# A change to a kernel

A Trainium2 kernel in raw Bass. Each change is traced through the code before it is run; then its result is given, and at the end why.

## The inputs

From the reference program:

~~~python
kernel_name = 'mk_prb_d1_jaxref_r8_591e25'
~~~

The reference program's inputs, by name, type and shape:

~~~text
L0_attn_x: float32 [8, 256, 128]
L0_attn_WQ: float32 [16, 8, 128]
L0_attn_WK: float32 [16, 8, 128]
L0_attn_WV: float32 [16, 8, 128]
L0_attn_WO: float32 [128, 128]
L0_attn_gamma: float32 [128]
L0_attn_beta: float32 [128]
L0_ffn_expert_tokens: float32 [8, 128]
L0_ffn_W1: float32 [8, 128, 512]
L0_ffn_b1: float32 [8, 512]
L0_ffn_W2: float32 [8, 512, 512]
L0_ffn_b2: float32 [8, 512]
L0_ffn_W3: float32 [8, 512, 128]
L0_ffn_b3: float32 [8, 128]
~~~

## The kernel

This version passes the check below. Parts that the changes do not touch are left out, as marked.

~~~python
import numpy as np
import concourse.bass as bass
from concourse import mybir
F32 = mybir.dt.float32
F32R = mybir.dt.float32r
BF16 = mybir.dt.bfloat16
I32 = mybir.dt.int32
U32 = mybir.dt.uint32
ALU = mybir.AluOpType
ACT = mybir.ActivationFunctionType
AX = mybir.AxisListType
NTOK, D, HID, NEXP = 2048, 128, 512, 8
NTT = NTOK // 128
NB, SEQ, NHEAD = 8, 256, 16
NT = 39
NTP = 40
LATE = 3
C_ID, C_MASK, C_BLK, C_CEN, C_AVG = 0, 128, 256, 384, 512
C_TAB = 640
C_HM = 1664
C_P, C_PM = 1668, 1669
C_IT = 1670
C_K = 1710
C_L = 1726
C_REP = 1790
C_N = 2302
B_IO, B_TRI, B_ONE, B_LM = 0, 128, 256, 384
B_N = 448
def constants():
    c = np.zeros((128, C_N), np.float32)
    p = np.arange(128)
    c[:, C_ID:C_ID + 128] = np.eye(128)
    c[:, C_MASK:C_MASK + 128] = p[None, :] >= p[:, None]
    same = (p[:, None] // 8) == (p[None, :] // 8)
    c[:, C_BLK:C_BLK + 128] = same
    c[:, C_CEN:C_CEN + 128] = np.eye(128) - same / 8.0
    c[:, C_AVG:C_AVG + 128] = same / 8.0
    ex = np.arange(0, 8, 2, dtype=np.float32) / np.float32(8)
    angle = np.power(np.float32(10.0), np.float32(-4.0) * ex).astype(np.float32)
    pos = np.arange(SEQ, dtype=np.float32)
    ang = (pos[None, :] * angle[(p % 8) // 2][:, None]).astype(np.float32).astype(np.float64)
    sgn = np.where(p % 2 == 0, -1.0, 1.0)[:, None]
    g = (1.0 - 2.0 ** (-5.0 - (p // 8)))[:, None]
    up, down = g ** pos[None, :], g ** -pos[None, :].astype(np.float64)
    for n, t in enumerate((np.cos(ang) * up, np.sin(ang) * sgn * up, np.cos(ang) * down, np.sin(ang) * sgn * down)):
        c[:, C_TAB + 256 * n:C_TAB + 256 * (n + 1)] = t
    for m in range(4):
        c[:, C_HM + m] = ((p // 8) % 4) == m
    c[:, C_P] = p
    c[:, C_PM] = p % 32
    c[:, C_IT:C_IT + NTP] = np.arange(NTP)
    c[:, C_K:C_K + 16] = 128 * np.arange(16)
    e = np.arange(8)
    c[:, C_L:C_L + 64] = (e[None, :] < e[:, None]).reshape(1, 64)
    m, part, u = p // 32, (p // 8) % 4, p % 8
    for n, use in enumerate((part < 2, part >= 2, part % 2 == 0, part % 2 == 1)):
        c[:, C_REP + 128 * n:C_REP + 128 * (n + 1)] = ((p[:, None] % 32) == (8 * m + u)[None, :]) & use[None, :]
    b = np.zeros((128, B_N), np.float32)
    b[:, B_IO:B_IO + 128] = p[None, :]
    b[:, B_TRI:B_TRI + 128] = p[:, None] < p[None, :]
    b[:, B_ONE:B_ONE + 128] = 1
    b[:, B_LM:B_LM + 64] = (e[None, :] < e[:, None]).reshape(1, 64)
    return c, b
class Queue:
    def __init__(self, sem):
        self.sem, self.n, self.ops = sem, 0, []
    def __call__(self, fn, *needs, sig=True):
        self.ops.append((fn, [x for x in needs if x is not None], sig))
        if sig:
            self.n += 1
            return (self.sem, self.n)
    def dma(self, fn, done, *needs):
        self.ops.append((fn, [x for x in needs if x is not None], done.sem))
        done.n += 16
        return (done.sem, done.n)
    def emit(self, eng):
        seen = {}
        for fn, needs, sig in self.ops:
            for sem, value in needs:
                if seen.get(sem.name, 0) < value:
                    eng.wait_ge(sem, value)
                    seen[sem.name] = value
            ins = fn()
            if sig is True:
                ins.then_inc(self.sem, 1)
            elif sig is not False:
                ins.then_inc(sig, 16)
class DmaSem:
    def __init__(self, sem):
        self.sem, self.n = sem, 0
def moe_retention_kernel(nc, x, wqkv, wvo, gb, etokT, w1, w2, w3, b1t, b23, cf, cb, out):
    def at(name, cols, dt, off, parts=128):
        return nc.alloc_sbuf_tensor_at(name, [parts, cols], dt, offset=off)
    R0 = 16512
# ... lines 95 to 102 left out
    b2s = at("b2s", 8 * 512, F32, B2O)
    b3s = at("b3s", 8 * 128, F32, B3O)
    o = F0
    ident = at("ident", 128, F32, o); o += 512
# ... lines 107 to 110 left out
    b1s = at("b1s", 32, F32, o); o += 128
# ... lines 112 to 121 left out
    ys = [at(f"ys{i}", 128, F32, o + 512 * i) for i in range(2)]; o += 1024
    assert o <= 229368
    o = G0
    cs = at("cs", 512, F32, o); o += 2048
    small = at("small", C_REP - C_HM, F32, o); o += 512
    cbs = at("cbs", B_N, BF16, o); o += 896
    wq = at("wq", 512, F32, o); o += 2048
    wv = at("wv", 256, F32, o); o += 1024
    gbt = at("gbt", 2, F32, o); o += 32
    et = at("et", 8, F32, o); o += 32
    xr = at("xr", 256, F32, o); o += 1024
    vs = at("vs", 128, F32, o); o += 512
    rt = at("rt", 256, F32, o); o += 1024
    sq = at("sq", 256, F32, o); o += 1024
    rs = at("rs", 256, F32, o); o += 1024
    rn = at("rn", 256, F32, o); o += 1024
    ob = [at(f"ob{i}", 256, F32, o) for i in range(1)] * 2; o += 1024
    qr = [at("qr0", 256, F32, o), at("qr1", 256, F32, o + 1024)]; o += 2048
    kr = [at("kr0", 256, F32, o), at("kr1", 256, F32, o + 1024)]; o += 2048
    st = at("st", 96, F32, o); o += 384
    mv = at("mv", 32, F32, o); o += 128
    rstd = at("rstd", 16, F32, o); o += 64
    eps = at("eps", 1, F32, o); o += 32
    assert o <= 229368, o
    A0 = W2H + 40960
    B0 = W2L + 40960
    C0, D0, E0 = W1O + 10240, B2O, W3O + 10240
    o = A0
    oh = [at(f"oh{i}", 128, BF16, o + 256 * i) for i in range(8)]; o += 2048
# ... lines 151 to 153 left out
    sc = at("sc", 128, F32, A0 + 1024)
    s0 = at("s0", 128, F32, A0 + 1536)
    msk = at("msk", 128, BF16, A0 + 2048)
    ne = at("ne", 8, F32, A0 + 2304)
# ... lines 158 to 165 left out
    tbh = at("tbh", 2 * NTP, F32, o); o += 320
    tbg = at("tbg", NTP, F32, o); o += 160
    tbe = at("tbe", NTP, F32, o - 480 - 256)
    assert o <= A0 + 4096
    xnt = at("xnt", 2048, F32, A0 + 4096)
    pt = [at(f"pt{i}", 512, F32, A0 + 12288 + 2048 * i) for i in range(6)]
    qx = at("qx", 4096, F32R, B0)
    xn = at("xn", 2048, F32, B0)
    kst = [at(f"kst{i}", 1024, F32R, B0 + 16384 + 4096 * i) for i in range(2)]
    gt = at("gt", 1024, BF16, B0 + 20480)
    eq = at("eq", 1024, BF16, B0 + 22528)
    vm = [at(f"vm{i}", 640, F32, C0 + 2560 * i) for i in range(2)]
    kt = at("kt", 128, F32, C0 + 5120)
    smt = at("smt", 128, F32, C0 + 5632)
    tab = at("tab", 1024, F32, D0)
    qh = at("qh", 256, F32R, D0 + 4096)
    ql = at("ql", 256, F32R, D0 + 5120)
    tmp = at("tmp", 512, F32, E0)
    repf = at("repf", 512, F32, A0 + 12288 + 10240)
    repm = at("repm", 512, F32R, E0 + 2048)
    kh = at("kh", 256, F32R, E0 + 4096)
    kl = at("kl", 256, F32R, E0 + 5120)
    ps = [nc.alloc_psum_tensor(f"ps{i}", [128, 512], F32) for i in range(8)]
    xnd = nc.dram_tensor("xnd", (NTOK, D), F32, kind="Internal").ap()
    cmask, cblk, ccen, cavg = (cs[:, 128 * i:128 * i + 128] for i in range(4))
    hm = lambda m: small[:, m:m + 1]
    pcol = small[:, C_P - C_HM:C_P - C_HM + 1]
    iot = small[:, C_IT - C_HM:C_IT - C_HM + NTP]
    k128 = small[:, C_K - C_HM:C_K - C_HM + 16]
    lm8 = small[:, C_L - C_HM:C_L - C_HM + 64]
    b_io, b_tri, b_one = (cbs[:, 128 * i:128 * i + 128] for i in range(3))
    b_lm = cbs[:, B_LM:B_LM + 64]
    S = lambda name: nc.alloc_semaphore(name)
    pe, act, dve, pool, sp = (Queue(S(f"q_{n}")) for n in ("pe", "act", "dve", "pool", "sp"))
    d_const, d_x, d_xn = DmaSem(S("d_const")), DmaSem(S("d_x")), DmaSem(S("d_xn"))
    d_bias, d_w13, d_b2 = DmaSem(S("d_bias")), DmaSem(S("d_w13")), DmaSem(S("d_b2"))
# ... lines 202 to 205 left out
    V, A, G, T = nc.vector, nc.scalar, nc.gpsimd, nc.tensor
# ... lines 207 to 209 left out
    e_x = []
    for i in range(4):
        e_x.append(sp.dma(lambda i=i: nc.sync.dma_start(xv[:, 4 * i:4 * i + 4, :], xt[:, 4 * i:4 * i + 4, :]), d_x4[i]))
    for dst_, src_ in ((ident[:], cf[:, 0:128]), (cs[:], cf[:, 128:640]), (small[:], cf[:, C_HM:C_REP]),
                       (tmp[:, 0:B_N], cb), (et[:], etokT), (wq[:], wqkv), (wv[:], wvo), (gbt[:], gb),
                       (tab[:], cf[:, C_TAB:C_TAB + 1024]), (repf[:], cf[:, C_REP:C_N])):
        e_c = act.dma(lambda a=dst_, b=src_: nc.scalar.dma_start(a, b), d_const)
    for c in range(2):
        e_vz = pool(lambda c=c: G.memset(vm[c][:], 0.0))
    act.dma(lambda: nc.scalar.dma_start(b1s[:], b1t), d_bias)
    e_b = act.dma(lambda: nc.scalar.dma_start(b3s[:], b23[:, 4096:5120].partition_broadcast(128)), d_bias)
    def load13(es, *needs):
        act.dma(lambda: nc.scalar.dma_start(w1s[:].rearrange("p (e k) -> p e k", e=8)[:, es],
                                            w1[es].rearrange("e p k -> p e k")), d_w13, *needs)
        return act.dma(lambda: nc.scalar.dma_start(
            w3s[:].rearrange("p (e c k) -> p e c k", e=8, c=4)[:, es].rearrange("p e c k -> p (e c) k"),
            w3[es].rearrange("e (c p) k -> p (e c) k", p=128)), d_w13, *needs)
# ... lines 227 to 233 left out
    staged = [0]
    w_done = {}
    EARLY = 4 * (8 - LATE)
    def stage(after=()):
        i = staged[0]
        staged[0] += 1
        src, hi, lo = pieces[i]
        b = i % 4
        ld = sp.dma(lambda: nc.sync.dma_start(stg[b][:], src), d_stg[b], last_lo[b])
        h = act(lambda: A.copy(hi, stg[b][:]), ld, *after)
        w_done["h"] = h
        if i >= EARLY and i % 3:
            last_lo[b] = dve(lambda: V.tensor_tensor(lo, stg[b][:], hi, ALU.subtract), h)
            w_done["v"] = last_lo[b]
        else:
            last_lo[b] = pool(lambda: G.tensor_tensor(lo, stg[b][:], hi, ALU.subtract), h)
            w_done["p"] = last_lo[b]
# ... lines 251 to 259 left out
    for t in range(16):
        e_xn.append(dve(lambda t=t: V.tensor_scalar(xn[:, 128 * t:128 * t + 128], xn[:, 128 * t:128 * t + 128],
                                                  mv[:, 2 * t:2 * t + 1], rstd[:, t:t + 1], ALU.subtract, ALU.mult), e))
    e_cb = dve(lambda: V.tensor_copy(cbs[:], tmp[:, 0:B_N]), e_c)
    e_rep = dve(lambda: V.tensor_copy(repm[:], repf[:]), e_c)
    e_st = sp.dma(lambda: nc.sync.dma_start(xnd.rearrange("(t p) d -> p t d", p=128), xv), d_xn, e_xn[15])
    e_xt = []
    for g in range(4):
        for t in range(4 * g, 4 * g + 4):
            e = e_tr = pe(lambda t=t, g=g: T.transpose(ps[g][:, 128 * (t % 4):128 * (t % 4) + 128],
                                                xn[:, 128 * t:128 * t + 128], ident[:]), e_xn[t], e_c)
        e_xt.append(act(lambda g=g: A.copy(xnt[:, 512 * g:512 * g + 512], ps[g][:]), e))
        for t in range(4 * g, 4 * g + 4):
            e_sc = pe(lambda t=t: T.matmul(ps[5][:, 8 * t:8 * t + 8], xnt[:, 128 * t:128 * t + 128], et[:],
                                           start=True, stop=True), e_xt[g])
    e_qz = pool(lambda: G.memset(qx[:].bitcast(F32), 0.0), e_st, e_tr)
    dve(lambda: V.tensor_scalar(b3s[:], b3s[:], 0.5, None, ALU.mult), e_b)
    state = {}
    r3 = lambda ap, a, b: ap.rearrange("p (a b) -> p a b", a=a, b=b)
    def dispatch():
        def step(fn, *needs):
            state["e"] = dve(fn, state.get("e"), *needs)
        scv = r3(sc[:], 16, 8)
        s_oth = scv.unsqueeze(2).to_broadcast([128, 16, 8, 8])
        s_own = scv.unsqueeze(3).to_broadcast([128, 16, 8, 8])
        four = lambda a: a.rearrange("p (t e f) -> p t e f", t=16, e=8)
        step(lambda: V.tensor_copy(sc[:], ps[5][:, 0:128]), e_sc, e_st)
        step(lambda: V.tensor_tensor(four(gt[:]), s_oth, s_own, ALU.is_gt))
        yield
        step(lambda: V.tensor_tensor(four(eq[:]), s_oth, s_own, ALU.is_equal))
# ... lines 290 to 295 left out
        R["gt"] = state["e"]
        step(lambda: V.tensor_scalar(msk[:], s0[:], 2.0, None, ALU.is_lt))
        e_m = state["e"]
        mv3 = r3(msk[:], 16, 8)
        pe(lambda: T.matmul(ps[5][:, 0:128], b_tri, msk[:], start=True, stop=False, skip_group_check=True), e_m, sig=False)
        for t in range(16):
            e_p = pe(lambda t=t: T.matmul(
                r3(ps[5][:, 8 * (t + 1):136], 16 - t, 8), b_one,
                mv3[:, t:t + 1, :].to_broadcast([128, 16 - t, 8]), start=False, stop=(t == 15), skip_group_check=True))
        yield
        step(lambda: V.tensor_copy(ne[:], ps[5][:, 128:136]), e_p)
        step(lambda: V.tensor_tensor(r3(cm[:], 8, 16), ne[:].unsqueeze(2).to_broadcast([128, 8, 16]),
                                     k128.unsqueeze(1).to_broadcast([128, 8, 16]), ALU.is_gt))
        step(lambda: V.tensor_reduce(ce[:], r3(cm[:], 8, 16), AX.X, ALU.add))
        step(lambda: V.tensor_tensor(r3(cm[:, 0:64], 8, 8), ce[:].unsqueeze(1).to_broadcast([128, 8, 8]),
                                     r3(lm8, 8, 8), ALU.mult))
        step(lambda: V.tensor_reduce(be[:], r3(cm[:, 0:64], 8, 8), AX.X, ALU.add))
        step(lambda: V.scalar_tensor_tensor(r3(s0[:], 16, 8), be[:].unsqueeze(1).to_broadcast([128, 16, 8]), 128.0,
                                            r3(ps[5][:, 0:128], 16, 8), ALU.mult, ALU.add))
        yield
        step(lambda: V.scalar_tensor_tensor(s1[:], s0[:], 1.0, msk[:], ALU.add, ALU.mult))
        step(lambda: V.tensor_reduce(dst[:, 0:16], r3(s1[:], 16, 8), AX.X, ALU.max))
        step(lambda: V.tensor_scalar(dst[:, 0:16], dst[:, 0:16], -1.0, None, ALU.add))
        step(lambda: V.scalar_tensor_tensor(s1[:], s0[:], -8192.0, msk[:], ALU.add, ALU.mult))
# ... lines 320 to 331 left out
        e0, used = state["e"], None
        bt3 = bt[:].rearrange("p (i k c) -> p i k c", i=8, k=2)
        for j in range(4):
# ... lines 335 to 342 left out
            for i in range(8 * j, 8 * j + 8):
                e = dve(lambda i=i: V.tensor_scalar(oh[i % 8][:], b_io, dpf[:, i:i + 1], None, ALU.is_equal), used)
            yield
            for i in range(8 * j, 8 * j + 8):
                used = pe(lambda i=i: T.matmul(r3(ps[5][:, 0:2 * NTP], 2, NTP), oh[i % 8][:], bt3[:, i % 8],
                                               start=(i == 0), stop=(i == 31)), e)
        state["e"] = e
        step(lambda: V.tensor_copy(tbh[:], ps[5][:, 0:2 * NTP]), used)
        step(lambda: V.tensor_scalar(tbg[:], tbh[:, 0:NTP], -1.0, 0.0, ALU.add, ALU.max))
        step(lambda: V.scalar_tensor_tensor(tbg[:], tbg[:], 128.0, tbh[:, NTP:2 * NTP], ALU.mult, ALU.add))
        step(lambda: V.tensor_copy(gidx[:], tbg[:]))
        step(lambda: V.tensor_scalar(tbe[:], tbh[:, 0:NTP], 0.0, 4096.0, ALU.is_equal, ALU.mult))
# ... lines 355 to 357 left out
    disp = dispatch()
    ov = out.rearrange("(b c p) d -> b p c d", p=128, c=2)
    xrv = x.rearrange("(b c p) d -> b p c d", p=128, c=2)
    mm = lambda o_, l, r, s=True, p=True: T.matmul(o_, l, r, start=s, stop=p, skip_group_check=True)
    R = {}
    d_ob = DmaSem(S("d_ob"))
    tabv = {0: tab[:, 0:512], 1: tab[:, 512:1024]}
    def proj(b, n):
        xs = xnt[:, 256 * b:256 * b + 256]
        for k in range(2):
            e = pe(lambda k=k: mm(ps[n][:, 256 * k:256 * k + 256], wq[:, 256 * n + 128 * k:256 * n + 128 * k + 128], xs),
                   R.get(("qx", n, b - 1)), e_xt[b // 2], e_c)
        dstb = (qr, kr)[n][b % 2]
        hi, lo = ((qh, ql), (kh, kl))[n]
        e = dve(lambda: V.tensor_tensor(tmp[:], ps[n][:], tabv[n], ALU.mult), e, e_cb, R.get("tmp"))
        R["tmp"] = R["rot", n, b] = dve(lambda: V.tensor_tensor(dstb[:], tmp[:, 0:256], tmp[:, 256:512], ALU.add), e,
                                        R.get(("cross", b - 2)), R.get(("kt", b - 2)))
        e = act(lambda: A.copy(hi[:], dstb[:]), R["tmp"], R.get(("rep", n, b - 1)))
        R["lo", n, b] = pool(lambda: G.tensor_tensor(lo[:], dstb[:], hi[:], ALU.subtract), e, R.get(("rep", n, b - 1)))
    def stack(b, n):
        hi, lo = ((qh, ql), (kh, kl))[n]
        for g in range(4):
            rows, cols = slice(32 * g, 32 * g + 32), slice(256 * (g // 2), 256 * (g // 2) + 256)
            for k, (src, s_) in enumerate(((hi, True), (lo, False))):
                w = repm[rows, 256 * n + 128 * k:256 * n + 128 * k + 128]
                R["rep", n, b] = pe(lambda g=g, src=src, s_=s_, w=w, rows=rows, cols=cols: mm(
                    ps[g % 2][:, cols], w, src[rows, :], s_, not s_), R["lo", n, b],
                    R["repg", n, g - 2, b] if g > 1 else None, R["rot", 0, b], R["rot", 1, b],
                    R.get(("stk", 1, b)) if n == 0 else None, R.get(("stkv", b)) if n == 0 else None, e_rep)
            R["repg", n, g, b] = R["rep", n, b]
    def unstack_k(b):
        for i in range(2):
            R["stk", 1, b] = act(lambda i=i: A.copy(
                kst[b % 2][:].rearrange("p (j i c) -> p j i c", j=2, i=2)[:, :, i, :], r3(ps[i][:], 2, 256)),
                                 R["repg", 1, 2 + i, b], R.get(("sc", b - 2)), R.get("gt"))
    def unstack_q(b):
        qv = qx[:].rearrange("p (j i m c) -> p j i m c", j=2, i=2, m=4)
        for i, eng, copy in ((0, act, A.copy), (1, dve, V.tensor_copy)):
            for m in range(4):
                rows = slice(32 * m, 32 * m + 32)
                e = eng(lambda i=i, m=m, rows=rows, copy=copy: copy(
                    qv[rows, :, i, m, :], r3(ps[i][rows, :], 2, 256)),
                    R["repg", 0, 2 + i, b], R.get(("sc", b - 1)), e_qz)
            R["qx", i, b] = e
        R["stk", 0, b] = R["qx", 0, b]
        R["stkd", b] = R["qx", 1, b]
    def projv(b):
        for c in range(2):
            e = pe(lambda c=c: mm(ps[2][:, 128 * c:128 * c + 128],
                                  xnt[:, 256 * b + 128 * c:256 * b + 128 * c + 128], wv[:, 0:128]),
                   R.get(("smt", b - 1)))
        for c in range(2):
            R["vm", b] = act(lambda c=c: A.copy(
                vm[c][:].rearrange("p (g m u) -> p g m u", g=4, m=4)[:, :, :, 0:8],
                ps[2][:, 128 * c:128 * c + 128].rearrange("p (g m u) -> p g m u", g=4, m=4)),
                e, R.get(("av", b - 1)), e_vz)
        R["vs", b] = act(lambda: A.copy(vs[:], ps[2][:, 0:128]), e, R.get(("s", b - 1)))
    def ktrans(b):
        e = pe(lambda: T.transpose(ps[2][:, 256:384], kr[b % 2][:, 0:128], ident[:]), R["rot", 1, b], R["vs", b])
        R["kt", b] = act(lambda: A.copy(kt[:], ps[2][:, 256:384]), e, R.get(("s", b - 1)))
    def smat(b):
        R["s", b] = pe(lambda: mm(ps[2][:, 384:512], kt[:], vs[:]), R["kt", b])
        R["smt", b] = dve(lambda: V.tensor_tensor(smt[:], ps[2][:, 384:512], cblk, ALU.mult), R["s", b],
                          R.get(("cross", b - 1)))
    def score(b, i):
        c, g = divmod(i, 4)
        n = 8 * b + i
        bank, p = 3 + n % 2, pt[n % 6]
        qv = qx[:].rearrange("p (g m c i) -> p g m c i", g=4, m=4, c=2)
        R["sc", b] = pe(lambda: mm(r3(ps[bank][:], 4, 128), kst[b % 2][:, 256 * g + 128 * c:256 * g + 128 * c + 128],
                                   qv[:, g, :, c, :]),
                        R["qx", g % 2, b], R["stk", 1, b], R.get(("evac", n - 2)))
        if g == 3 or i == 2:
            e = R["evac", n] = act(lambda: A.copy(p[:], ps[bank][:]), R["sc", b], R.get(("avn", n - 6)), e_rep)
            R["p", n] = pool(lambda: G.affine_select(out=r3(p[:], 4, 128), in_=r3(p[:], 4, 128),
                                                     compare_op=ALU.is_ge, fill=0.0, base=0,
                                                     pattern=[[0, 4], [1, 128]], channel_multiplier=-1), e)
        else:
            R["p", n] = R["evac", n] = dve(lambda: V.tensor_tensor(
                r3(p[:], 4, 128), r3(ps[bank][:], 4, 128), cmask.unsqueeze(1).to_broadcast([128, 4, 128]), ALU.mult),
                R["sc", b], R.get(("avn", n - 6)), e_rep)
    def cross(b):
        R["cross", b] = pe(lambda: mm(ps[6][:, 128:256], smt[:], qr[b % 2][:, 128:256], True, False), R["smt", b],
                           R.get(("rt", b - 1)))
    def av(b, c):
        for m in range(4):
            for g in range(4):
                n = 8 * b + 4 * c + g
                e = pe(lambda m=m, g=g, n=n: mm(ps[6][32 * g:32 * g + 32, 128 * c:128 * c + 128],
                                                vm[c][:, 160 * g + 32 * m:160 * g + 32 * m + 32],
                                                pt[n % 6][:, 128 * m:128 * m + 128], c == 0 and m == 0, m == 3),
                       R["p", n], R["vm", b], R.get(("rt", b - 1)))
                R["avn", n] = R["av", b] = e
    def evac(b):
        R["rt", b] = act(lambda: A.copy(rt[:], ps[6][:, 0:256]), R["av", b], R.get(("cen", b - 1)))
    def centre(b):
        R["cen", b] = pe(lambda: mm(ps[7][:, 0:256], ccen, rt[:]), R["rt", b], R.get(("base", b - 1)))
        R["sq", b] = act(lambda: A.activation(sq[:], ps[7][:, 0:256], ACT.Square), R["cen", b], R.get(("var", b - 1)))
    def var(b):
        R["var", b] = pe(lambda: mm(ps[7][:, 256:512], cavg, sq[:]), R["sq", b])
        e = act(lambda: A.activation(rs[:], ps[7][:, 256:512], ACT.Sqrt, bias=eps[:]), R["var", b], R.get(("rn", b - 1)))
        e = dve(lambda: V.reciprocal(rs[:], rs[:]), e)
        e = dve(lambda: V.tensor_tensor(rn[:], ps[7][:, 0:256], rs[:], ALU.mult), e, R.get(("y", b - 1)))
        R["rn", b] = dve(lambda: V.tensor_scalar(rn[:], rn[:], gbt[:, 0:1], gbt[:, 1:2], ALU.mult, ALU.add), e)
    def wout(b):
        ld = sp.dma(lambda: nc.sync.dma_start(xr[:].rearrange("p (c d) -> p c d", c=2), xrv[b]), d_xr, R.get(("base", b - 1)))
        for c in range(2):
            R["y", b] = pe(lambda c=c: mm(ps[7][:, 256 + 128 * c:384 + 128 * c], rn[:, 128 * c:128 * c + 128],
                                          wv[:, 128:256]), R["rn", b])
        R["base", b] = dve(lambda: V.tensor_tensor(ob[0][:], ps[7][:, 256:512], xr[:], ALU.add), R["y", b], ld,
                           R.get(("ost", b - 1)))
        R["ost", b] = act.dma(lambda: nc.scalar.dma_start(ov[b], ob[0][:].rearrange("p (c d) -> p c d", c=2)),
                              d_ob, R["base", b])
    proj(0, 1)
    proj(0, 0)
    stack(0, 1)
    unstack_k(0)
    stack(0, 0)
    unstack_q(0)
    projv(0)
    for b in range(NB):
        more = b + 1 < NB
        score(b, 0)
        score(b, 1)
        if more:
            proj(b + 1, 1)
        for _ in range(0 if b else 4):
            next(disp)
        score(b, 2)
        if b:
            centre(b - 1)
        ktrans(b)
        score(b, 3)
        if more:
            proj(b + 1, 0)
        smat(b)
        if b:
            var(b - 1)
        if staged[0] < EARLY:
            stage()
        score(b, 4)
        av(b, 0)
        score(b, 5)
        if more:
            stack(b + 1, 1)
            unstack_k(b + 1)
        if staged[0] < EARLY:
            stage()
        score(b, 6)
        cross(b)
        if b:
            wout(b - 1)
        score(b, 7)
        if more:
            stack(b + 1, 0)
            unstack_q(b + 1)
        av(b, 1)
        evac(b)
        if more:
            projv(b + 1)
        for _ in range(2):
            if staged[0] < EARLY:
                stage()
        next(disp, None)
        next(disp, None)
    for _ in disp:
        pass
    late = [R["av", NB - 1], R["sc", NB - 1], R["cross", NB - 1], R["p", 8 * NB - 1], state["e"]]
    e_b2 = act.dma(lambda: nc.scalar.dma_start(b2s[:], b23[:, 0:4096].partition_broadcast(128)), d_b2, *late)
    stage(late)
    centre(NB - 1)
    stage(late)
    var(NB - 1)
    stage(late)
    wout(NB - 1)
    while staged[0] < 32:
        stage(late)
    attn_end = [R["y", NB - 1], R["base", NB - 1], R["rn", NB - 1], R["ost", NB - 1], R["p", 8 * NB - 1], state["e"]]
    e_w13b = load13(slice(8 - LATE, 8), *late)
    weights = [w_done["v"], w_done["p"], e_b2]
    X = {}
    regs, vregs = {}, {}
    def gather(t):
        X["g", t] = pool.dma(lambda: nc.gpsimd.indirect_dma_start(
            xg[t % 4][:], None, xnd, bass.IndirectOffsetOnAxis(ap=gidx[:, t:t + 1], axis=0)),
            d_g[t % 4], X.get(("xT", t - 4)), state["e"], e_st, *attn_end, *(weights if t == 2 else []))
    def xtrans(t):
        X["xT", t] = pe(lambda: T.transpose(ps[5][:, 0:128], xg[t % 4][:], ident[:]), X["g", t], X.get(("x", t - 1)))
        X["x", t] = act(lambda: A.copy(xf[t % 2][:], ps[5][:, 0:128]), X["xT", t], X.get(("L1", t - 2)))
    def loadreg(t):
        regs[t] = nc.tensor.value_load(exi[0:1, t:t + 1], min_val=0, max_val=7)
    def fetch(t):
        def copy():
            vregs[t] = nc.vector.value_load(exi[0:1, t:t + 1], min_val=0, max_val=7)
            return V.tensor_copy(w1c[:], w1s[:, bass.ds(vregs[t] * 512, 512)])
        X["w1", t] = dve(copy, X.get(("L1", t - 1)), e_w13b, state["e"], *attn_end)
    def layer1(t):
        def piece(c):
            if c == 0 and t < 2:
                loadreg(t)
            return mm(ps[0][:, 128 * c:128 * c + 128], w1c[:, 128 * c:128 * c + 128], xf[t % 2][:])
# ... lines 559 to 567 left out
    def high(t):
        X["h1h", t] = act(lambda: A.copy(h1h[:], g1[:]), X["g1", t], X.get(("L2", t - 1)))
    def low(t):
        X["h1l", t] = dve(lambda: V.tensor_tensor(h1l[:], g1[:], h1h[:], ALU.subtract), X["h1h", t], X.get(("L2", t - 1)))
    def layer2(t):
        bank = ps[2]
        def rhs(w, c):
            return w[:, bass.ds(regs[t] * 2048 + 512 * c, 512)]
# ... lines 576 to 590 left out
    def trans2(t):
        for c in range(4):
            X["T2", t] = pe(lambda c=c: T.transpose(ps[3][:, 128 * c:128 * c + 128], g2[:, 128 * c:128 * c + 128],
                                                    ident[:]), X["g2", t], X.get(("h2", t - 1)))
        X["h2", t] = act(lambda: A.copy(h2t[t % 2][:], ps[3][:]), X["T2", t], X.get(("L3", t - 2)))
    def layer3(t):
        bank = ps[4][:, 0:128]
        def rhs(c):
            return w3s[:, bass.ds(regs[t] * 512 + 128 * c, 128)]
        for c in range(4):
            X["L3", t] = pe(lambda c=c: mm(bank, h2t[t % 2][:, 128 * c:128 * c + 128], rhs(c), c == 0, c == 3),
                            X["h2", t], X.get(("ys", t - 1)))
        X["ys", t] = dve(lambda: V.scalar_tensor_tensor(ys[t % 2][:], bank, 0.5, b3s[:, bass.ds(vregs[t] * 128, 128)],
                                                        ALU.mult, ALU.add), X["L3", t], X.get(("add", t - 2)))
    def scatter(t):
        X["add", t] = pool.dma(lambda: nc.gpsimd.indirect_dma_start(
            out, bass.IndirectOffsetOnAxis(ap=sidx[:, t:t + 1], axis=0), ys[t % 2][:], None,
            bounds_check=NTOK - 1, oob_is_err=False, compute_op=ALU.add),
            d_s, X["ys", t], X.get(("add", t - 1)), *attn_end)
# ... lines 610 to 636 left out
    with nc.Block() as block:
        @block.sync
        def _(eng):
            sp.emit(eng)
        @block.scalar
        def _(eng):
            act.emit(eng)
        @block.vector
        def _(eng):
            dve.emit(eng)
        @block.gpsimd
        def _(eng):
            pool.emit(eng)
        @block.tensor
        def _(eng):
            pe.emit(eng)
def kernel(**inputs):
# ... lines 654 to 660 left out
    cf, cb = constants()
# ... lines 662 to 674 left out
    aps = {k: nc.dram_tensor(f"in_{k}", v.shape, mybir.dt.from_np(v.dtype), kind="ExternalInput").ap()
           for k, v in arrays.items()}
    out = nc.dram_tensor("out_0", (NTOK, D), F32, kind="ExternalOutput").ap()
# ... lines 678 to 681 left out
~~~

## The check

Each version is built for the chip and then run in the instruction-level simulator with its race detector on. The run must end, and the outputs must be finite and agree with the reference within bounds. A version can fail by a data race, a semaphore race, a deadlock, NaN or inf, wrong values, a read of memory that it has not written, or a refusal by the build. The simulator fills memory that was never written with NaN and refuses most reads of bytes that still belong to an earlier tile.

## Change 1, to the kernel above

~~~diff
--- before.py
+++ after.py
@@ -15,15 +15,14 @@
 NT = 39
 NTP = 40
 LATE = 3
-C_ID, C_MASK, C_BLK, C_CEN, C_AVG = 0, 128, 256, 384, 512
-C_TAB = 640
-C_HM = 1664
-C_P, C_PM = 1668, 1669
-C_IT = 1670
-C_K = 1710
-C_L = 1726
-C_REP = 1790
-C_N = 2302
+C_ID, C_MASK, C_BLK, C_CEN = 0, 128, 256, 384
+C_TAB = 512
+C_P = 1536
+C_IT = 1537
+C_K = 1577
+C_L = 1593
+C_REP = 1657
+C_N = 2169
 B_IO, B_TRI, B_ONE, B_LM = 0, 128, 256, 384
 B_N = 448
 def constants():
@@ -34,7 +33,6 @@
     same = (p[:, None] // 8) == (p[None, :] // 8)
     c[:, C_BLK:C_BLK + 128] = same
     c[:, C_CEN:C_CEN + 128] = np.eye(128) - same / 8.0
-    c[:, C_AVG:C_AVG + 128] = same / 8.0
     ex = np.arange(0, 8, 2, dtype=np.float32) / np.float32(8)
     angle = np.power(np.float32(10.0), np.float32(-4.0) * ex).astype(np.float32)
     pos = np.arange(SEQ, dtype=np.float32)
@@ -44,10 +42,7 @@
     up, down = g ** pos[None, :], g ** -pos[None, :].astype(np.float64)
     for n, t in enumerate((np.cos(ang) * up, np.sin(ang) * sgn * up, np.cos(ang) * down, np.sin(ang) * sgn * down)):
         c[:, C_TAB + 256 * n:C_TAB + 256 * (n + 1)] = t
-    for m in range(4):
-        c[:, C_HM + m] = ((p // 8) % 4) == m
     c[:, C_P] = p
-    c[:, C_PM] = p % 32
     c[:, C_IT:C_IT + NTP] = np.arange(NTP)
     c[:, C_K:C_K + 16] = 128 * np.arange(16)
     e = np.arange(8)
@@ -76,7 +71,7 @@
     def emit(self, eng):
         seen = {}
         for fn, needs, sig in self.ops:
-            for sem, value in needs:
+            for sem, value in (x for n in needs for x in (n if isinstance(n, list) else [n])):
                 if seen.get(sem.name, 0) < value:
                     eng.wait_ge(sem, value)
                     seen[sem.name] = value
@@ -122,8 +117,8 @@
     ys = [at(f"ys{i}", 128, F32, o + 512 * i) for i in range(2)]; o += 1024
     assert o <= 229368
     o = G0
-    cs = at("cs", 512, F32, o); o += 2048
-    small = at("small", C_REP - C_HM, F32, o); o += 512
+    cs = at("cs", 384, F32, o); o += 1536
+    small = at("small", C_REP - C_P, F32, o); o += 512
     cbs = at("cbs", B_N, BF16, o); o += 896
     wq = at("wq", 512, F32, o); o += 2048
     wv = at("wv", 256, F32, o); o += 1024
@@ -133,9 +128,11 @@
     vs = at("vs", 128, F32, o); o += 512
     rt = at("rt", 256, F32, o); o += 1024
     sq = at("sq", 256, F32, o); o += 1024
-    rs = at("rs", 256, F32, o); o += 1024
     rn = at("rn", 256, F32, o); o += 1024
-    ob = [at(f"ob{i}", 256, F32, o) for i in range(1)] * 2; o += 1024
+    ob = at("ob", 256, F32, o); o += 1024
+    qh = at("qh", 256, F32R, o); o += 1024
+    ql = at("ql", 256, F32R, o); o += 1024
+    vr = at("vr", 32, F32, o); o += 128
     qr = [at("qr0", 256, F32, o), at("qr1", 256, F32, o + 1024)]; o += 2048
     kr = [at("kr0", 256, F32, o), at("kr1", 256, F32, o + 1024)]; o += 2048
     st = at("st", 96, F32, o); o += 384
@@ -169,7 +166,7 @@
     assert o <= A0 + 4096
     xnt = at("xnt", 2048, F32, A0 + 4096)
     pt = [at(f"pt{i}", 512, F32, A0 + 12288 + 2048 * i) for i in range(6)]
-    qx = at("qx", 4096, F32R, B0)
+    qx = [at("qx0", 4096, F32R, B0), at("qx1", 4096, F32R, D0 + 4096)]
     xn = at("xn", 2048, F32, B0)
     kst = [at(f"kst{i}", 1024, F32R, B0 + 16384 + 4096 * i) for i in range(2)]
     gt = at("gt", 1024, BF16, B0 + 20480)
@@ -178,8 +175,6 @@
     kt = at("kt", 128, F32, C0 + 5120)
     smt = at("smt", 128, F32, C0 + 5632)
     tab = at("tab", 1024, F32, D0)
-    qh = at("qh", 256, F32R, D0 + 4096)
-    ql = at("ql", 256, F32R, D0 + 5120)
     tmp = at("tmp", 512, F32, E0)
     repf = at("repf", 512, F32, A0 + 12288 + 10240)
     repm = at("repm", 512, F32R, E0 + 2048)
@@ -187,12 +182,11 @@
     kl = at("kl", 256, F32R, E0 + 5120)
     ps = [nc.alloc_psum_tensor(f"ps{i}", [128, 512], F32) for i in range(8)]
     xnd = nc.dram_tensor("xnd", (NTOK, D), F32, kind="Internal").ap()
-    cmask, cblk, ccen, cavg = (cs[:, 128 * i:128 * i + 128] for i in range(4))
-    hm = lambda m: small[:, m:m + 1]
-    pcol = small[:, C_P - C_HM:C_P - C_HM + 1]
-    iot = small[:, C_IT - C_HM:C_IT - C_HM + NTP]
-    k128 = small[:, C_K - C_HM:C_K - C_HM + 16]
-    lm8 = small[:, C_L - C_HM:C_L - C_HM + 64]
+    cmask, cblk, ccen = (cs[:, 128 * i:128 * i + 128] for i in range(3))
+    pcol = small[:, C_P - C_P:C_P - C_P + 1]
+    iot = small[:, C_IT - C_P:C_IT - C_P + NTP]
+    k128 = small[:, C_K - C_P:C_K - C_P + 16]
+    lm8 = small[:, C_L - C_P:C_L - C_P + 64]
     b_io, b_tri, b_one = (cbs[:, 128 * i:128 * i + 128] for i in range(3))
     b_lm = cbs[:, B_LM:B_LM + 64]
     S = lambda name: nc.alloc_semaphore(name)
@@ -210,14 +204,13 @@
     e_x = []
     for i in range(4):
         e_x.append(sp.dma(lambda i=i: nc.sync.dma_start(xv[:, 4 * i:4 * i + 4, :], xt[:, 4 * i:4 * i + 4, :]), d_x4[i]))
-    for dst_, src_ in ((ident[:], cf[:, 0:128]), (cs[:], cf[:, 128:640]), (small[:], cf[:, C_HM:C_REP]),
+    for dst_, src_ in ((ident[:], cf[:, 0:128]), (cs[:], cf[:, 128:512]), (small[:], cf[:, C_P:C_REP]),
                        (tmp[:, 0:B_N], cb), (et[:], etokT), (wq[:], wqkv), (wv[:], wvo), (gbt[:], gb),
                        (tab[:], cf[:, C_TAB:C_TAB + 1024]), (repf[:], cf[:, C_REP:C_N])):
         e_c = act.dma(lambda a=dst_, b=src_: nc.scalar.dma_start(a, b), d_const)
     for c in range(2):
         e_vz = pool(lambda c=c: G.memset(vm[c][:], 0.0))
-    act.dma(lambda: nc.scalar.dma_start(b1s[:], b1t), d_bias)
-    e_b = act.dma(lambda: nc.scalar.dma_start(b3s[:], b23[:, 4096:5120].partition_broadcast(128)), d_bias)
+    e_b = act.dma(lambda: nc.scalar.dma_start(b1s[:], b1t), d_bias)
     def load13(es, *needs):
         act.dma(lambda: nc.scalar.dma_start(w1s[:].rearrange("p (e k) -> p e k", e=8)[:, es],
                                             w1[es].rearrange("e p k -> p e k")), d_w13, *needs)
@@ -263,6 +256,7 @@
     e_cb = dve(lambda: V.tensor_copy(cbs[:], tmp[:, 0:B_N]), e_c)
     e_rep = dve(lambda: V.tensor_copy(repm[:], repf[:]), e_c)
     e_st = sp.dma(lambda: nc.sync.dma_start(xnd.rearrange("(t p) d -> p t d", p=128), xv), d_xn, e_xn[15])
+    psd = ps[6][:, 256:392]
     e_xt = []
     for g in range(4):
         for t in range(4 * g, 4 * g + 4):
@@ -270,10 +264,10 @@
                                                 xn[:, 128 * t:128 * t + 128], ident[:]), e_xn[t], e_c)
         e_xt.append(act(lambda g=g: A.copy(xnt[:, 512 * g:512 * g + 512], ps[g][:]), e))
         for t in range(4 * g, 4 * g + 4):
-            e_sc = pe(lambda t=t: T.matmul(ps[5][:, 8 * t:8 * t + 8], xnt[:, 128 * t:128 * t + 128], et[:],
-                                           start=True, stop=True), e_xt[g])
-    e_qz = pool(lambda: G.memset(qx[:].bitcast(F32), 0.0), e_st, e_tr)
-    dve(lambda: V.tensor_scalar(b3s[:], b3s[:], 0.5, None, ALU.mult), e_b)
+            e_sc = pe(lambda t=t: T.matmul(psd[:, 8 * t:8 * t + 8], xnt[:, 128 * t:128 * t + 128], et[:],
+                                           start=True, stop=True, skip_group_check=True), e_xt[g])
+    pool(lambda: G.memset(qx[1][:].bitcast(F32), 0.0))
+    e_qz = pool(lambda: G.memset(qx[0][:].bitcast(F32), 0.0), e_st, e_tr)
     state = {}
     r3 = lambda ap, a, b: ap.rearrange("p (a b) -> p a b", a=a, b=b)
     def dispatch():
@@ -283,7 +277,7 @@
         s_oth = scv.unsqueeze(2).to_broadcast([128, 16, 8, 8])
         s_own = scv.unsqueeze(3).to_broadcast([128, 16, 8, 8])
         four = lambda a: a.rearrange("p (t e f) -> p t e f", t=16, e=8)
-        step(lambda: V.tensor_copy(sc[:], ps[5][:, 0:128]), e_sc, e_st)
+        step(lambda: V.tensor_copy(sc[:], psd[:, 0:128]), e_sc, e_st)
         step(lambda: V.tensor_tensor(four(gt[:]), s_oth, s_own, ALU.is_gt))
         yield
         step(lambda: V.tensor_tensor(four(eq[:]), s_oth, s_own, ALU.is_equal))
@@ -297,13 +291,13 @@
         step(lambda: V.tensor_scalar(msk[:], s0[:], 2.0, None, ALU.is_lt))
         e_m = state["e"]
         mv3 = r3(msk[:], 16, 8)
-        pe(lambda: T.matmul(ps[5][:, 0:128], b_tri, msk[:], start=True, stop=False, skip_group_check=True), e_m, sig=False)
+        pe(lambda: T.matmul(psd[:, 0:128], b_tri, msk[:], start=True, stop=False, skip_group_check=True), e_m, sig=False)
         for t in range(16):
             e_p = pe(lambda t=t: T.matmul(
-                r3(ps[5][:, 8 * (t + 1):136], 16 - t, 8), b_one,
+                r3(psd[:, 8 * (t + 1):136], 16 - t, 8), b_one,
                 mv3[:, t:t + 1, :].to_broadcast([128, 16 - t, 8]), start=False, stop=(t == 15), skip_group_check=True))
         yield
-        step(lambda: V.tensor_copy(ne[:], ps[5][:, 128:136]), e_p)
+        step(lambda: V.tensor_copy(ne[:], psd[:, 128:136]), e_p)
         step(lambda: V.tensor_tensor(r3(cm[:], 8, 16), ne[:].unsqueeze(2).to_broadcast([128, 8, 16]),
                                      k128.unsqueeze(1).to_broadcast([128, 8, 16]), ALU.is_gt))
         step(lambda: V.tensor_reduce(ce[:], r3(cm[:], 8, 16), AX.X, ALU.add))
@@ -311,7 +305,8 @@
                                      r3(lm8, 8, 8), ALU.mult))
         step(lambda: V.tensor_reduce(be[:], r3(cm[:, 0:64], 8, 8), AX.X, ALU.add))
         step(lambda: V.scalar_tensor_tensor(r3(s0[:], 16, 8), be[:].unsqueeze(1).to_broadcast([128, 16, 8]), 128.0,
-                                            r3(ps[5][:, 0:128], 16, 8), ALU.mult, ALU.add))
+                                            r3(psd[:, 0:128], 16, 8), ALU.mult, ALU.add))
+        R["psd"] = state["e"]
         yield
         step(lambda: V.scalar_tensor_tensor(s1[:], s0[:], 1.0, msk[:], ALU.add, ALU.mult))
         step(lambda: V.tensor_reduce(dst[:, 0:16], r3(s1[:], 16, 8), AX.X, ALU.max))
@@ -344,10 +339,14 @@
                 e = dve(lambda i=i: V.tensor_scalar(oh[i % 8][:], b_io, dpf[:, i:i + 1], None, ALU.is_equal), used)
             yield
             for i in range(8 * j, 8 * j + 8):
-                used = pe(lambda i=i: T.matmul(r3(ps[5][:, 0:2 * NTP], 2, NTP), oh[i % 8][:], bt3[:, i % 8],
-                                               start=(i == 0), stop=(i == 31)), e)
-        state["e"] = e
-        step(lambda: V.tensor_copy(tbh[:], ps[5][:, 0:2 * NTP]), used)
+                used = pe(lambda i=i: T.matmul(r3(psd[:, 0:2 * NTP], 2, NTP), oh[i % 8][:], bt3[:, i % 8],
+                                               start=(i % 8 == 0), stop=(i % 8 == 7),
+                                               skip_group_check=True), e, R.get("rt"))
+            if j == 0:
+                R["psd"] = dve(lambda: V.tensor_copy(tbh[:], psd[:, 0:2 * NTP]), used)
+            else:
+                R["psd"] = dve(lambda: V.tensor_tensor(tbh[:], tbh[:], psd[:, 0:2 * NTP], ALU.add), used, R["psd"])
+        state["e"] = R["psd"]
         step(lambda: V.tensor_scalar(tbg[:], tbh[:, 0:NTP], -1.0, 0.0, ALU.add, ALU.max))
         step(lambda: V.scalar_tensor_tensor(tbg[:], tbg[:], 128.0, tbh[:, NTP:2 * NTP], ALU.mult, ALU.add))
         step(lambda: V.tensor_copy(gidx[:], tbg[:]))
@@ -366,7 +365,7 @@
         xs = xnt[:, 256 * b:256 * b + 256]
         for k in range(2):
             e = pe(lambda k=k: mm(ps[n][:, 256 * k:256 * k + 256], wq[:, 256 * n + 128 * k:256 * n + 128 * k + 128], xs),
-                   R.get(("qx", n, b - 1)), e_xt[b // 2], e_c)
+                   R.get(("kst", 1 - n, b - 1)), e_xt[b // 2], e_c)
         dstb = (qr, kr)[n][b % 2]
         hi, lo = ((qh, ql), (kh, kl))[n]
         e = dve(lambda: V.tensor_tensor(tmp[:], ps[n][:], tabv[n], ALU.mult), e, e_cb, R.get("tmp"))
@@ -376,42 +375,43 @@
         R["lo", n, b] = pool(lambda: G.tensor_tensor(lo[:], dstb[:], hi[:], ALU.subtract), e, R.get(("rep", n, b - 1)))
     def stack(b, n):
         hi, lo = ((qh, ql), (kh, kl))[n]
+        bank = ((ps[0], ps[5]), (ps[1], ps[0]))[n]
+        free = (R["rot", 0, b], R.get(("qx", 1, b - 1))) if n == 0 else (R["rot", 1, b], R["qx", 0, b])
         for g in range(4):
             rows, cols = slice(32 * g, 32 * g + 32), slice(256 * (g // 2), 256 * (g // 2) + 256)
             for k, (src, s_) in enumerate(((hi, True), (lo, False))):
                 w = repm[rows, 256 * n + 128 * k:256 * n + 128 * k + 128]
-                R["rep", n, b] = pe(lambda g=g, src=src, s_=s_, w=w, rows=rows, cols=cols: mm(
-                    ps[g % 2][:, cols], w, src[rows, :], s_, not s_), R["lo", n, b],
-                    R["repg", n, g - 2, b] if g > 1 else None, R["rot", 0, b], R["rot", 1, b],
-                    R.get(("stk", 1, b)) if n == 0 else None, R.get(("stkv", b)) if n == 0 else None, e_rep)
-            R["repg", n, g, b] = R["rep", n, b]
+                e = pe(lambda g=g, src=src, s_=s_, w=w, rows=rows, cols=cols: mm(
+                    bank[g % 2][:, cols], w, src[rows, :], s_, not s_), R["lo", n, b],
+                    R["rep", n, g - 2, b] if g > 1 else None, free[g % 2], e_rep)
+            R["rep", n, g, b] = R["rep", n, b] = e
     def unstack_k(b):
-        for i in range(2):
-            R["stk", 1, b] = act(lambda i=i: A.copy(
-                kst[b % 2][:].rearrange("p (j i c) -> p j i c", j=2, i=2)[:, :, i, :], r3(ps[i][:], 2, 256)),
-                                 R["repg", 1, 2 + i, b], R.get(("sc", b - 2)), R.get("gt"))
-    def unstack_q(b):
-        qv = qx[:].rearrange("p (j i m c) -> p j i m c", j=2, i=2, m=4)
-        for i, eng, copy in ((0, act, A.copy), (1, dve, V.tensor_copy)):
-            for m in range(4):
+        for i, bank, eng, copy in ((0, ps[1], act, A.copy), (1, ps[0], dve, V.tensor_copy)):
+            R["kst", i, b] = eng(lambda i=i, bank=bank, copy=copy: copy(
+                kst[b % 2][:].rearrange("p (j i c) -> p j i c", j=2, i=2)[:, :, i, :], r3(bank[:], 2, 256)),
+                                 R["rep", 1, 2 + i, b], R.get(("sc", b - 2)), R.get("gt"))
+    def unstack_q(b, i):
+        qv = qx[b % 2][:].rearrange("p (j i m c) -> p j i m c", j=2, i=2, m=4)
+        R["qx", i, b] = []
+        for eng, copy, ms in ((act, A.copy, (0, 1)), (dve, V.tensor_copy, (2, 3))):
+            for m in ms:
                 rows = slice(32 * m, 32 * m + 32)
-                e = eng(lambda i=i, m=m, rows=rows, copy=copy: copy(
-                    qv[rows, :, i, m, :], r3(ps[i][rows, :], 2, 256)),
-                    R["repg", 0, 2 + i, b], R.get(("sc", b - 1)), e_qz)
-            R["qx", i, b] = e
-        R["stk", 0, b] = R["qx", 0, b]
-        R["stkd", b] = R["qx", 1, b]
+                e = eng(lambda m=m, rows=rows, copy=copy: copy(
+                    qv[rows, :, i, m, :], r3(ps[(0, 5)[i]][rows, :], 2, 256)),
+                    R["rep", 0, 2 + i, b], R.get(("sc", b - 2)), e_qz)
+            R["qx", i, b].append(e)
     def projv(b):
         for c in range(2):
-            e = pe(lambda c=c: mm(ps[2][:, 128 * c:128 * c + 128],
-                                  xnt[:, 256 * b + 128 * c:256 * b + 128 * c + 128], wv[:, 0:128]),
-                   R.get(("smt", b - 1)))
+            R["v", b] = pe(lambda c=c: mm(ps[2][:, 128 * c:128 * c + 128],
+                                          xnt[:, 256 * b + 128 * c:256 * b + 128 * c + 128], wv[:, 0:128]),
+                           R.get(("smt", b - 1)), R.get(("vm", b - 1)))
+    def unpackv(b):
         for c in range(2):
             R["vm", b] = act(lambda c=c: A.copy(
                 vm[c][:].rearrange("p (g m u) -> p g m u", g=4, m=4)[:, :, :, 0:8],
                 ps[2][:, 128 * c:128 * c + 128].rearrange("p (g m u) -> p g m u", g=4, m=4)),
-                e, R.get(("av", b - 1)), e_vz)
-        R["vs", b] = act(lambda: A.copy(vs[:], ps[2][:, 0:128]), e, R.get(("s", b - 1)))
+                R["v", b], R.get(("av", b - 1)), e_vz)
+        R["vs", b] = act(lambda: A.copy(vs[:], ps[2][:, 0:128]), R["v", b], R.get(("s", b - 1)))
     def ktrans(b):
         e = pe(lambda: T.transpose(ps[2][:, 256:384], kr[b % 2][:, 0:128], ident[:]), R["rot", 1, b], R["vs", b])
         R["kt", b] = act(lambda: A.copy(kt[:], ps[2][:, 256:384]), e, R.get(("s", b - 1)))
@@ -423,10 +423,10 @@
         c, g = divmod(i, 4)
         n = 8 * b + i
         bank, p = 3 + n % 2, pt[n % 6]
-        qv = qx[:].rearrange("p (g m c i) -> p g m c i", g=4, m=4, c=2)
+        qv = qx[b % 2][:].rearrange("p (g m c i) -> p g m c i", g=4, m=4, c=2)
         R["sc", b] = pe(lambda: mm(r3(ps[bank][:], 4, 128), kst[b % 2][:, 256 * g + 128 * c:256 * g + 128 * c + 128],
                                    qv[:, g, :, c, :]),
-                        R["qx", g % 2, b], R["stk", 1, b], R.get(("evac", n - 2)))
+                        R["qx", g % 2, b], R["kst", g % 2, b], R.get(("evac", n - 2)))
         if g == 3 or i == 2:
             e = R["evac", n] = act(lambda: A.copy(p[:], ps[bank][:]), R["sc", b], R.get(("avn", n - 6)), e_rep)
             R["p", n] = pool(lambda: G.affine_select(out=r3(p[:], 4, 128), in_=r3(p[:], 4, 128),
@@ -446,88 +446,101 @@
                 e = pe(lambda m=m, g=g, n=n: mm(ps[6][32 * g:32 * g + 32, 128 * c:128 * c + 128],
                                                 vm[c][:, 160 * g + 32 * m:160 * g + 32 * m + 32],
                                                 pt[n % 6][:, 128 * m:128 * m + 128], c == 0 and m == 0, m == 3),
-                       R["p", n], R["vm", b], R.get(("rt", b - 1)))
+                       R["p", n], R["vm", b], R.get(("rt", b - 1)), R.get("psd"))
                 R["avn", n] = R["av", b] = e
     def evac(b):
-        R["rt", b] = act(lambda: A.copy(rt[:], ps[6][:, 0:256]), R["av", b], R.get(("cen", b - 1)))
+        R["rt"] = R["rt", b] = act(lambda: A.copy(rt[:], ps[6][:, 0:256]), R["av", b], R.get(("cen", b - 1)))
     def centre(b):
-        R["cen", b] = pe(lambda: mm(ps[7][:, 0:256], ccen, rt[:]), R["rt", b], R.get(("base", b - 1)))
-        R["sq", b] = act(lambda: A.activation(sq[:], ps[7][:, 0:256], ACT.Square), R["cen", b], R.get(("var", b - 1)))
-    def var(b):
-        R["var", b] = pe(lambda: mm(ps[7][:, 256:512], cavg, sq[:]), R["sq", b])
-        e = act(lambda: A.activation(rs[:], ps[7][:, 256:512], ACT.Sqrt, bias=eps[:]), R["var", b], R.get(("rn", b - 1)))
-        e = dve(lambda: V.reciprocal(rs[:], rs[:]), e)
-        e = dve(lambda: V.tensor_tensor(rn[:], ps[7][:, 0:256], rs[:], ALU.mult), e, R.get(("y", b - 1)))
-        R["rn", b] = dve(lambda: V.tensor_scalar(rn[:], rn[:], gbt[:, 0:1], gbt[:, 1:2], ALU.mult, ALU.add), e)
+        for c in range(2):
+            e = pe(lambda c=c: mm(ps[7][:, 128 * c:128 * c + 128], rt[:, 128 * c:128 * c + 128], ccen),
+                   R["rt", b], R.get(("base", b - 1)))
+        R["cen", b] = e
+        e = act(lambda: A.activation(sq[:], ps[7][:, 0:256], ACT.Square), e, R.get(("y", b - 1)))
+        e = dve(lambda: V.tensor_reduce(vr[:], r3(sq[:], 32, 8), AX.X, ALU.add), e)
+        e = act(lambda: A.activation(vr[:], vr[:], ACT.Sqrt, bias=eps[:], scale=0.125), e)
+        e = dve(lambda: V.reciprocal(vr[:], vr[:]), e)
+        R["rn", b] = dve(lambda: V.tensor_tensor(r3(rn[:], 32, 8), r3(ps[7][:, 0:256], 32, 8),
+                                                 vr[:].unsqueeze(2).to_broadcast([128, 32, 8]), ALU.mult), e,
+                         R.get(("back", b - 1)))
+    def back(b):
+        for c in range(2):
+            R["back", b] = pe(lambda c=c: T.transpose(ps[7][:, 256 + 128 * c:384 + 128 * c],
+                                                      rn[:, 128 * c:128 * c + 128], ident[:]),
+                              R["rn", b], R.get(("an", b - 1)))
+        R["an", b] = act(lambda: A.activation(sq[:], ps[7][:, 256:512], ACT.Identity, bias=gbt[:, 1:2],
+                                              scale=gbt[:, 0:1]), R["back", b])
     def wout(b):
         ld = sp.dma(lambda: nc.sync.dma_start(xr[:].rearrange("p (c d) -> p c d", c=2), xrv[b]), d_xr, R.get(("base", b - 1)))
         for c in range(2):
-            R["y", b] = pe(lambda c=c: mm(ps[7][:, 256 + 128 * c:384 + 128 * c], rn[:, 128 * c:128 * c + 128],
-                                          wv[:, 128:256]), R["rn", b])
-        R["base", b] = dve(lambda: V.tensor_tensor(ob[0][:], ps[7][:, 256:512], xr[:], ALU.add), R["y", b], ld,
+            R["y", b] = pe(lambda c=c: mm(ps[7][:, 128 * c:128 * c + 128], sq[:, 128 * c:128 * c + 128],
+                                          wv[:, 128:256]), R["an", b])
+        R["base", b] = dve(lambda: V.tensor_tensor(ob[:], ps[7][:, 0:256], xr[:], ALU.add), R["y", b], ld,
                            R.get(("ost", b - 1)))
-        R["ost", b] = act.dma(lambda: nc.scalar.dma_start(ov[b], ob[0][:].rearrange("p (c d) -> p c d", c=2)),
-                              d_ob, R["base", b])
+        R["ost", b] = sp.dma(lambda: nc.sync.dma_start(ov[b], ob[:].rearrange("p (c d) -> p c d", c=2)),
+                             d_ob, R["base", b])
+    proj(0, 0)
     proj(0, 1)
-    proj(0, 0)
+    stack(0, 0)
+    unstack_q(0, 0)
+    unstack_q(0, 1)
     stack(0, 1)
     unstack_k(0)
-    stack(0, 0)
-    unstack_q(0)
     projv(0)
+    unpackv(0)
     for b in range(NB):
         more = b + 1 < NB
         score(b, 0)
+        if more:
+            proj(b + 1, 0)
         score(b, 1)
-        if more:
-            proj(b + 1, 1)
-        for _ in range(0 if b else 4):
-            next(disp)
-        score(b, 2)
         if b:
             centre(b - 1)
         ktrans(b)
+        for _ in range(1 if b else 5):
+            next(disp, None)
+        score(b, 2)
+        if more:
+            proj(b + 1, 1)
         score(b, 3)
-        if more:
-            proj(b + 1, 0)
         smat(b)
-        if b:
-            var(b - 1)
         if staged[0] < EARLY:
             stage()
         score(b, 4)
         av(b, 0)
+        if b:
+            back(b - 1)
         score(b, 5)
+        if more:
+            stack(b + 1, 0)
+            unstack_q(b + 1, 0)
+        score(b, 6)
+        if more:
+            unstack_q(b + 1, 1)
+            projv(b + 1)
+        cross(b)
+        score(b, 7)
+        if b:
+            wout(b - 1)
         if more:
             stack(b + 1, 1)
             unstack_k(b + 1)
-        if staged[0] < EARLY:
-            stage()
-        score(b, 6)
-        cross(b)
-        if b:
-            wout(b - 1)
-        score(b, 7)
-        if more:
-            stack(b + 1, 0)
-            unstack_q(b + 1)
         av(b, 1)
         evac(b)
         if more:
-            projv(b + 1)
+            unpackv(b + 1)
         for _ in range(2):
             if staged[0] < EARLY:
                 stage()
-        next(disp, None)
-        next(disp, None)
     for _ in disp:
         pass
     late = [R["av", NB - 1], R["sc", NB - 1], R["cross", NB - 1], R["p", 8 * NB - 1], state["e"]]
-    e_b2 = act.dma(lambda: nc.scalar.dma_start(b2s[:], b23[:, 0:4096].partition_broadcast(128)), d_b2, *late)
+    act.dma(lambda: nc.scalar.dma_start(b2s[:], b23[:, 0:4096].partition_broadcast(128)), d_b2, *late)
+    e_b2 = act.dma(lambda: nc.scalar.dma_start(b3s[:], b23[:, 4096:5120].partition_broadcast(128)), d_b2, *late)
+    dve(lambda: V.tensor_scalar(b3s[:], b3s[:], 0.5, None, ALU.mult), e_b2)
     stage(late)
     centre(NB - 1)
     stage(late)
-    var(NB - 1)
+    back(NB - 1)
     stage(late)
     wout(NB - 1)
     while staged[0] < 32:
~~~

### Trace

1. Hunks in order.
   - The constant layout loses C_AVG, C_HM and C_PM. `emit` flattens list needs.
   - `cs` shrinks to 384 columns and `small` to 121. `rs` goes; `vr`, `qh` and `ql` join the G region; `ob` is a single tensor.
   - `qx` becomes two buffers, the second at D0+4096.
   - The b3s load and scaling move to after attention.
   - Dispatch's PSUM moves from ps[5] to `psd = ps[6][:, 256:392]`, and tbh is summed over four groups.
   - proj, stack and unstack get new waits, and stack and unstack new banks (0, 1, 5).
   - The norm is done token-major, with a `back` transpose. The output store moves to SP, and the loop is reordered.

2. Constants. 512+1024=1536, +1=1537, +40=1577, +16=1593, +64=1657, +512=2169. `small` takes 484 bytes of its 512. `cf[:,128:512]` holds mask, blk and cen, the order in which the three slices are unpacked. Consistent.

3. G region: -512 (cs), -1024 (rs), +2048 (qh, ql), +128 (vr) = +640 bytes. G0 is not printed, so the total cannot be formed; the growth is small.

4. List needs. `R["qx", i, b]` holds two (sem, value) tuples, one ACT and one DVE. `isinstance(n, list)` expands them, while a tuple is wrapped. `R.get` giving None is filtered at the top level. stack(0,1) reads `R["qx", 0, 0]` after unstack_q(0,0) has set it, and `R["rep", n, g-2, b]` is set two trips earlier. No name is missing.

5. Does qx[1] overlay live data? It covers D0+4096 to D0+20480. tab ends at D0+4096, and qh and ql have left. b2s covers the first 16384 bytes from B2O; the last 4096 bytes match b3s if B3O follows (B3O is not printed). The b2s and b3s DMAs wait `late`, which has `R["sc", 7]`, the last reader of qx[1], and tab's reader precedes that. The memset of qx[1] has no needs, but e_qz is later on the Pool queue, so its count covers both. Closed for the printed tensors.

6. b3s. e_b2 is 32 after two increments, so the scaling waits for both loads. Does the later `ys` read see the scaled values? After the scaling on DVE comes centre(7), whose rn step waits the DVE count of the reciprocal, a later value. That wait covers the scaling. e_b is now 16 for b1s; its reader in layer1 is partly left out.

7. psd shares bank 6 with av and cross, and the Trainium skill's PSUM page says a starting matmul clears bits over the whole bank in its quadrants. Does a psd start fall inside an open group? In an iteration the PE order is: disp steps after ktrans, av(b,0), cross(b) with start, then av(b,1) accumulating onto cross. Between cross and av(b,1) come score 7, wout and stack, which use banks 3/4, 7, 1 and 0. Inside dispatch, the b_tri start and its 16 accumulations stand between two yields. The tbh matmuls now start at i%8==0 and stop at i%8==7 inside one step, so no sum is open across a yield. Clearing bits leaves psd's data in place.

8. Do two engines collide on bank 6? The s0 step and each tbh step set R["psd"], and av waits it. evac waits av, so ACT reads after DVE has read. Each tbh matmul waits R["rt"], the last evac. For j=1, `e` is a later DVE count than the tbh copy of j=0. At b=0 five steps run before av(0,0). The printed yields reach R["psd"] on the third; up to two hidden ones still fit. Dispatch is partly left out, so this rests on the printed yields.

9. tbh: copied at j=0 from 80 columns, added at j=1 to 3 with a wait on R["psd"], and state["e"] becomes the last. One PSUM operand per instruction, which is legal. tbh has its own bytes; tbe overlays part of the 256 bytes before it, as earlier, and only after the loop.

10. Banks 0, 1 and 5, from b=0. proj(0,0) fills ps[0] and rot 0 follows; proj(0,1) fills ps[1]. stack(0,0) writes ps[0] after rot 0, and ps[5] with no earlier reader. stack(0,1) writes ps[1] after rot 1 and ps[0] after both qx-0 copies. kst 0 reads ps[1] and kst 1 reads ps[0]. proj(b+1,0) waits `R["kst", 1, b]`, the last reader of ps[0]; proj(b+1,1) waits kst 0. stack(b+1,0) waits both qx-1 copies for ps[5]. Trip 6 repeats this for b=7, with no proj after it.

11. unstack_q has ACT read rows 0-63 and DVE rows 64-127 of one bank, perhaps together. Is that a bank conflict? The PSUM page states that different quadrants of one bank may be accessed at once, and measured such pairs clean. Rows 0-63 are quadrants 0-1, rows 64-127 quadrants 2-3. Not a conflict.

12. qx and kst reuse. qx[b%2] and kst[b%2] wait sc(b-2). kst[1] overlays gt and eq; R["gt"] is set in the five early steps, before unstack_k(1). score uses i=g%2 for both, matching the (j i) layouts.

13. projv(b+1) runs before evac(b): it waits smt(b) and vm(b). vs(b) is its remaining reader, and ktrans(b), earlier on PE, waited vs(b). In the loop vm is written only in unpackv, after av(b).

14. Norm. rt_chunk.T @ ccen gives centred tokens × features, as ccen is symmetric. 32 groups of 8 are summed, then sqrt(0.125·sum+eps), reciprocal and multiply. `back` transposes to features × tokens, where gbt columns 0 and 1 are per-partition scale and bias, and sq feeds the output matmul. The algebra agrees with the removed form.

15. Its hazards. Square waits y(b-1), the last reader of sq. `an` rewrites sq after back, so after the reduce. vr's reuse follows y, hence rn. ps[7] 0:256 is rewritten by wout after `an`, which is after rn; centre waits base. back waits rn and the previous `an`. ACT's gbt read follows PE work that waited e_c.

16. Deadlock? Each need is a value from an instruction emitted earlier in program order, and each queue keeps that order. The SP store waits base, whose xr load is ahead of it. No cycle forms. Stages: 3 per trip, 24 slots for 20 early pieces; w_done["v"] and ["p"] are both set by the end.

17. Weighing. No printed line leaves a hazard open. The riskiest access is the psd traffic in bank 6, closed by `R.get("psd")` in av and `R.get("rt")` in the tbh matmuls. Remaining doubt lies in hidden dispatch yields, B3O and the G total. The forecast is a pass.

Verdict before the run: it passes the check (chance of passing: 79 in 100).

### Result

The version passed the check.

## Why change 1 passed

A near version failed with a data race:

~~~text
PsumBankConflict: PSUM bank conflict (core 0): DVE READ(ps6) and the earlier PE WRITE(ps6) both use PSUM bank 6, partitions 0-31, and nothing orders them: the earlier instruction is PE instruction #129 and engine DVE is only synchronized with PE instructions through #120.
Prior Instruction I-3797 :  PE Matmult out=[dt.float32@ps6_set+128:[[512, 32], [1, 128]]] in=[dt.float32@pt4_135_set+256:[[512, 128], [1, 128]], dt.float32@vm1_145_set+64:[[640, 128], [1, 32]]] start_tensor_calc=False stop_tensor_calc=False tile_size=(128, 32) tile_position=(0, 0)  update:S[q_pe]++1
[cut]
~~~

From that version to this one:

~~~diff
--- before.py
+++ after.py
@@ -307,4 +307,5 @@
         step(lambda: V.scalar_tensor_tensor(r3(s0[:], 16, 8), be[:].unsqueeze(1).to_broadcast([128, 16, 8]), 128.0,
                                             r3(psd[:, 0:128], 16, 8), ALU.mult, ALU.add))
+        R["psd"] = state["e"]
         yield
         step(lambda: V.scalar_tensor_tensor(s1[:], s0[:], 1.0, msk[:], ALU.add, ALU.mult))
@@ -340,8 +341,11 @@
             for i in range(8 * j, 8 * j + 8):
                 used = pe(lambda i=i: T.matmul(r3(psd[:, 0:2 * NTP], 2, NTP), oh[i % 8][:], bt3[:, i % 8],
-                                               start=(i == 0), stop=(i == 31),
-                                               skip_group_check=True), e)
-        state["e"] = e
-        step(lambda: V.tensor_copy(tbh[:], psd[:, 0:2 * NTP]), used)
+                                               start=(i % 8 == 0), stop=(i % 8 == 7),
+                                               skip_group_check=True), e, R.get("rt"))
+            if j == 0:
+                R["psd"] = dve(lambda: V.tensor_copy(tbh[:], psd[:, 0:2 * NTP]), used)
+            else:
+                R["psd"] = dve(lambda: V.tensor_tensor(tbh[:], tbh[:], psd[:, 0:2 * NTP], ALU.add), used, R["psd"])
+        state["e"] = R["psd"]
         step(lambda: V.tensor_scalar(tbg[:], tbh[:, 0:NTP], -1.0, 0.0, ALU.add, ALU.max))
         step(lambda: V.scalar_tensor_tensor(tbg[:], tbg[:], 128.0, tbh[:, NTP:2 * NTP], ALU.mult, ALU.add))
@@ -443,8 +447,8 @@
                                                 vm[c][:, 160 * g + 32 * m:160 * g + 32 * m + 32],
                                                 pt[n % 6][:, 128 * m:128 * m + 128], c == 0 and m == 0, m == 3),
-                       R["p", n], R["vm", b], R.get(("rt", b - 1)))
+                       R["p", n], R["vm", b], R.get(("rt", b - 1)), R.get("psd"))
                 R["avn", n] = R["av", b] = e
     def evac(b):
-        R["rt", b] = act(lambda: A.copy(rt[:], ps[6][:, 0:256]), R["av", b], R.get(("cen", b - 1)))
+        R["rt"] = R["rt", b] = act(lambda: A.copy(rt[:], ps[6][:, 0:256]), R["av", b], R.get(("cen", b - 1)))
     def centre(b):
         for c in range(2):
@@ -493,6 +497,6 @@
             centre(b - 1)
         ktrans(b)
-        for _ in range(0 if b else 4):
-            next(disp)
+        for _ in range(1 if b else 5):
+            next(disp, None)
         score(b, 2)
         if more:
@@ -528,6 +532,4 @@
             if staged[0] < EARLY:
                 stage()
-        next(disp, None)
-        next(disp, None)
     for _ in disp:
         pass
~~~

The easiest place to break was PSUM bank 6. The change moves the dispatch sums to `psd = ps[6][:, 256:392]`, while `av` and `cross` write columns 0 to 255 of the same bank and `evac` reads them. Disjoint columns do not help: the PSUM skill page puts a collision at bank and quadrant, and the message speaks of bank 6, partitions 0-31.

The near version shows the gap. A DVE read of ps6 met PE instruction #129, whose printed operands (`vm1`, `pt4`, output at `ps6_set+128`, 32 partitions by 128 columns) are those of an `av` matmul with c = 1. DVE was synchronized with PE only through #120. The message does not name the read, but in the printed code DVE reads `ps[6]` only through `psd`, in dispatch. With `range(0 if b else 4)` the near version took its fifth dispatch step only after `av(0, 1)`; here five steps run before `av(0, 0)`.

Two added waits order later uses in both directions. `R["psd"]` is set after the `s0` step and after every `tbh` step, and `av` takes `R.get("psd")`, so PE does not write until DVE has read. The `tbh` matmuls take `R.get("rt")`, so PE does not write `psd` until ACT has evacuated. Each group of eight now starts, stops and is read inside one step, and the steps are pulled after `ktrans`, before that trip's `av(b, 0)`. So no `psd` sum stays open across `cross`, whose start would clear the bank's written-bits.

On a chip. No chip run of this version is shown, and a pass in the simulator leaves that open.

The trace in hindsight. The forecast was right. Step 8 decided it, with step 7 for the open sums; both name the lines that separate the near version from this one.

Step 6 holds: in `centre` the first later DVE wait on DVE's own count is for the `V.reciprocal(vr[:], vr[:])` result needed by rn. Step 5 leaves the place of b3s open, since B3O is not printed.

Step 8 rested on dispatch yields that are partly left out, step 3 on a total that cannot be formed. The pass settles the total, and, for the simulator only, the yields and the B3O doubt.

To carry over. When a sum is moved into a PSUM bank that other matmuls already use, check by bank and quadrant, not by column, that every engine's read of each user is waited on before the other user's next write, and that no sum stays open across a start in that bank and quadrant.
